# A change to a kernel

A Trainium2 kernel in raw Bass. Each change is traced through the code before it is run; then its result is given, and at the end why.

## The inputs

From the reference program:

~~~python
kernel_name = 'mk_conv_attn_hybrid_d2_conv_nchw128_6d66e5'
~~~

The reference program's inputs, by name, type and shape:

~~~text
x: float32 [8, 128, 56, 56]
L0_conv_offset_w: float32 [18, 128, 3, 3]
L0_conv_offset_b: float32 [18]
L0_conv_conv_w: float32 [128, 128, 3, 3]
L1_attn_Wq: float32 [128, 128]
L1_attn_Wk: float32 [128, 128]
L1_attn_Wv: float32 [128, 128]
L1_ffn_gate_w: float32 [64, 128]
L1_ffn_gate_b: float32 [64]
L1_ffn_weight1: float32 [64, 129, 512]
L1_ffn_weight2: float32 [64, 513, 128]
~~~

## The kernel

This version passes the check below. Parts that the changes do not touch are left out, as marked.

~~~python
from contextlib import ExitStack
import numpy as np
import concourse.bass as bass
from concourse import mybir
F32 = mybir.dt.float32
I32 = mybir.dt.int32
U32 = mybir.dt.uint32
ALU = mybir.AluOpType
ACT = mybir.ActivationFunctionType
AXX = mybir.AxisListType.X
P = 128
B, C, H, W = 8, 128, 56, 56
N = H * W
TILES = -(-N // P)
NP = TILES * P
LAST = N - (TILES - 1) * P
ALL = B * TILES
HP = H + 2
TAPS = 9
E = 64
TOP = 8
# ... lines 22 to 24 left out
CHUNK = 512
PER = CHUNK // P
# ... lines 27 to 33 left out
XW = 64
BLOCK = 2 * XW
PLANE = HP * BLOCK
RING = 5
# ... lines 38 to 42 left out
SLOTS = 32
T1_GROUPS = 4
LAG_S, LAG_V, LAG_T = 6, 7, 8
EXPERTS, WSLOTS = 4, 4
WHALF = EXPERTS * HID
NEG = -3.0e38
# ... lines 49 to 54 stand in the diff
    (1, "E", "vals", -1, 6), (1, "M", "query", -1, 6),
    (2, "L", "turn_xf", -1, 4),
    (3, "E", "logit", -1, 4), (3, "F", "gstat", 1, 0),
    (4, "L", "keys", 0, 0),
    (5, "E", "vals", 0, 0), (5, "M", "chunk", 1, 0), (5, "L", "query", 0, 0),
# ... lines 60 to 80 left out
SHARES = [(k, min(2 * CHUNK, N - k)) for k in range(0, N, 2 * CHUNK)]
# ... lines 82 to 91 left out
def misc_order():
    order = [("gstat", 0, 0)]
# ... lines 94 to 97 left out
    for step in range(END):
# ... lines 99 to 106 left out
    return sum((u[0] in MISC_BY_DVE) == mine for u in MISC_ORDER[:MISC_AT[use] + 1])
MISC_COUNT = {u: misc_count(u) for u in MISC_ORDER}
def chunks_of(i):
    total = (i + 1) * P
    return [(k, min(CHUNK, total - k)) for k in range(0, total, CHUNK)]
def chunks_in(t):
    return len(chunks_of(t % TILES)) if 0 <= t < ALL else 0
# ... lines 114 to 119 stand in the diff
    return [(b + 1, n)] if b + 1 < B and 0 <= n < ROW_GROUPS else []
def inner_rounds(step):
    return range(1, max(chunks_in(step - LAG_V), chunks_in(step - LAG_S) - 2, 2))
def ring_order():
    order = [("gstat", 0, 0)]
    for what, n in FIRST_ORDER:
# ... lines 126 to 131 stand in the diff
        order += misc_at(step, "E")
        order += [("rows", *k) for k in rows_of(step)]
# ... lines 134 to 144 stand in the diff
RING_AT = {u: k for k, u in enumerate(RING_ORDER)}
assert len(RING_AT) == len(RING_ORDER)
def slot(b, i):
    return ((GPI * b + i // PER) * PER + i % PER) % SLOTS
# ... lines 149 to 164 left out
        self.after, self.sem, self.n = after, sem, 0
# ... lines 166 to 169 left out
def hybrid_kernel(nc, x_cm, x_tok, off_w, off_b, conv_w, wq, wk, wv, gate_w, gate_b, w1, w2,
# ... lines 171 to 176 left out
    with ExitStack() as ctx:
# ... lines 178 to 182 left out
        ident = ctx.enter_context(nc.sbuf_tensor("ident", [P, P], F32))
# ... lines 184 to 193 left out
    r, at = k % WSLOTS, slice(k * EXPERTS, (k + 1) * EXPERTS)
# ... lines 195 to 200 left out
def first_part(nc, x_cm, x_tok, off_w, off_b, conv_w, wq, wk, wv, gate_w, gate_b, w1, w2, base, b1_t, b2, pooled, ident, shared, w_in,
               c_base, c_ident, c_mask, c_group, c_sel, pair_table, t2_dram, pm_dram, rz_dram):
    with ExitStack() as ctx:
        def sb(name, shape, dt=F32):
            return ctx.enter_context(nc.sbuf_tensor(name, shape, dt))
        def psum(name):
            return ctx.enter_context(nc.psum_tensor(name, [P, 512], F32))
# ... lines 208 to 213 stand in the diff
        offw_t = sb("offw_t", [P, TAPS, OFF_COLS])
        sel = sb("sel", [P, 18])
# ... lines 216 to 218 left out
        gate_t = sb("gate_t", [P, E])
        xpad = shared[:, 0:HP * XW]
# ... lines 221 to 230 stand in the diff
        g_cols = TAPS * 2 * C
        g = [shared[:, 2 * WHALF + r * g_cols:2 * WHALF + (r + 1) * g_cols].rearrange("p (n c) -> p n c", n=TAPS)
# ... lines 233 to 235 left out
        t1 = sb("t1", [P, T1_GROUPS * PER, C])
        bn_a, mv_a = sb("bn_a", [P, 6]), sb("mv_a", [P, T1_GROUPS * PER, 2])
# ... lines 238 to 259 stand in the diff
        pm_tok = middle[:, 0:TILES * E].rearrange("p (t e) -> p t e", e=E)
        qf, qi, tmp, fx1, eq, om, a = (
# ... lines 262 to 267 left out
        first_image = keys[:, 0:N]
        zero = prob[0:XW, 0:C]
# ... lines 270 to 276 stand in the diff
        x_in = sem("x_in")
# ... lines 278 to 283 left out
        stats_done, affine_done, normalised, indexed = (
            sem("stats_done"), sem("affine_done"), sem("normalised"), sem("indexed"))
        indexed_early = sem("indexed_early")
        rows_tp, rows_ev = sem("rows_tp"), sem("rows_ev")
# ... lines 288 to 293 stand in the diff
        replaced, lexp_done, rz_done, chosen = sem("replaced"), sem("lexp_done"), sem("rz_done"), sem("chosen")
        dve_link = sem("dve_link")
        def filled(after, use):
# ... lines 297 to 305 stand in the diff
            at = slot(b, k0 // P) * P
            return keys[:, at:at + w]
        block = ctx.enter_context(nc.Block())
        @block.sync
        def _(sp):
# ... lines 311 to 320 left out
            for dst, src in ((ident[:], c_ident), (raw_off, off_w.rearrange("o c a k -> o (c a k)")),
                             (group[:], c_group)):
                sp.dma_start(dst, src).then_inc(const_in, 16)
# ... lines 324 to 331 stand in the diff
            for r in range(2):
                for y, j in ((0, 0), (HP - 2, 1), (HP - 1, 0), (HP - 1, 1)):
                    sp.dma_start(cells[r][y * XW:(y + 1) * XW, j], zero).then_inc(border_in, 16)
            def load_tokens(k):
# ... lines 336 to 341 left out
                at, row = k % T1_GROUPS * PER, b * N + gr * CHUNK
# ... lines 343 to 345 left out
                else:
                    sp.dma_start(t1[0:LAST, at, :], x_tok[row:row + LAST]).then_inc(xt_in[k % T1_GROUPS], 16)
# ... lines 348 to 353 left out
            for step in range(END):
                b, s = image_of(step)
                t = step - LAG_T
                if 0 <= t < ALL:
                    tb, i = image_of(t)
# ... lines 359 to 375 left out
                if 0 <= b - 1 < B:
                    if s == LCHOSEN[-1] + 1:
# ... lines 378 to 380 left out
                        sp.dma_start(rz_dram[b - 1], rz[:]).then_inc(rz_out, 16)
# ... lines 382 to 402 left out
        def _(pool):
            after = Waits(pool)
            pool.memset(xpad[:], 0.0).then_inc(zeroed, 1)
            pool.memset(prob[:, 0:C], 0.0).then_inc(zeroed, 1)
            pool.memset(offw_t[:], 0.0).then_inc(zeroed, 1)
# ... lines 408 to 413 stand in the diff
                if t < TURN:
                    after(indexed_early, 1)
                else:
                    after(indexed, b + 1)
# ... lines 418 to 426 left out
        def _(act):
            after = Waits(act)
            def normalise(k, part):
# ... lines 430 to 432 left out
                given = first_image.rearrange("p (y x) -> p y x", x=W)[:, y0:y1, :] if k == 0 else inner
                act.activation(inner, given, ACT.Identity, bias=nb[:, 0:1], scale=rs[:, 0:1]).then_inc(normalised, 1)
            def scale_first(t, p):
# ... lines 436 to 441 left out
                for n in range(3 * p, 3 * p + 3):
                    first = g[t % RING][:, n, 0:C]
                    last = act.activation(first, first, ACT.Copy, scale=wa[:, b % 2, i * TAPS + n:i * TAPS + n + 1])
                last.then_inc(scaled, 1)
            def keep_samples(t, p):
                after(smp_tp, PIECES * t + p + 1)
                act.activation(smp_t[p][:], ring_bank(("smp", t, p))[:, 0:3 * P], ACT.Copy).then_inc(smp_ev, 1)
            def keep_rows(k, n):
# ... lines 450 to 452 left out
                act.activation(rows_out[at % 2][:], ring_bank(("rows", k, n))[:].rearrange("p (i c) -> p i c", c=C),
                               ACT.Copy).then_inc(rows_ev, 1)
# ... lines 455 to 463 stand in the diff
                    return
                filled(after, use)
                if what == "chunk":
                    last = act.activation(offs[:, n % 2 * OFF_W:(n % 2 + 1) * OFF_W], ring_bank(use)[:, 0:OFF_W], ACT.Copy)
                elif what == "keys":
                    w = group_size(n) * P
                    after(scored, CHUNKS_BEFORE[max(b if n else b - 1, 0) * TILES])
# ... lines 471 to 477 stand in the diff
                    if k >= 2:
                        pb, pg = divmod(k - 2, GPI)
                        after(scored, CHUNKS_BEFORE[pb * TILES + pg * PER + group_size(pg)])
                    last = act.activation(qt[k % 2][:, 0:w], ring_bank(use)[:, 0:w], ACT.Copy)
                elif what == "turn_xf":
                    w = group_size(n) * P
                    last = act.activation(xf_t[:, 0:w], ring_bank(use)[:, 0:w], ACT.Copy)
                elif what == "logit":
                    w = min(CHUNK, N - n * CHUNK)
                    after(pm_out, 16 * b)
                    last = act.activation(logit[:, n * CHUNK:n * CHUNK + w], ring_bank(use)[0:E, 0:w], ACT.Identity,
                                          bias=gate_bias[:, 0:1])
# ... lines 490 to 500 left out
            act.activation(offw_t[:, :, 0:18], bank_r[3][:, 0:TAPS * 18].rearrange("p (t k) -> p t k", k=18),
                           ACT.Copy).then_inc(setup_ev, 1)
            for part in range(PARTS):
                normalise(0, part)
            for what, n in FIRST_ORDER:
                if what == "rows":
                    keep_rows(0, n)
                elif what == "setup":
                    after(setup_mm, 2)
                    for r in range(2):
                        act.activation(convw_t[:, 4 * r:4 * r + 4, :], ring_bank(("setup", 0, r))[:].rearrange("p (t o) -> p t o", o=P),
                                       ACT.Copy).then_inc(setup_ev, 1)
                    act.activation(convw_t[:, 8, :], ring_bank(("setup", 0, 2))[:, 0:P], ACT.Copy).then_inc(setup_ev, 1)
                    act.activation(wv_t[:], ring_bank(("setup", 0, 2))[:, P:2 * P], ACT.Copy).then_inc(setup_ev, 1)
                    act.activation(wqk[:], ring_bank(("setup", 0, 2))[:, 2 * P:3 * P], ACT.Copy, scale=SCALE).then_inc(setup_ev, 1)
                    act.activation(gate_t[:], ring_bank(("setup", 0, 2))[:, 3 * P:3 * P + E], ACT.Copy).then_inc(setup_ev, 1)
# ... lines 517 to 520 left out
            for step in range(END):
                b, s = image_of(step)
                v = step - LAG_V
                samples_first = step < ALL and chunks_in(step - LAG_S) == 1
                if samples_first:
                    for p in range(PIECES):
                        keep_samples(step, p)
# ... lines 528 to 540 stand in the diff
                    keep_rows(k, n)
                for use in misc_at(step, "F"):
                    keep_misc(use)
                if 0 <= b - 1 < B:
                    for k, (at, w) in enumerate(SHARES):
                        if s == LEXP[k]:
                            after(replaced, b)
# ... lines 548 to 565 stand in the diff
                    if early and pieces:
                        scale_first(step + 1, pieces.pop(0))
                    if c >= 2 and parts:
                        normalise(b + 1, parts.pop(0))
# ... lines 570 to 576 left out
        def _(dve):
            after = Waits(dve)
            link = Link(after, dve_link)
# ... lines 580 to 652 left out
            def index_rows(k, tiles):
# ... lines 654 to 657 left out
                dve.scalar_tensor_tensor(table_of(idx, k, tiles), qy, float(BLOCK), d, ALU.mult, ALU.add)\
                   .then_inc(indexed_early if tiles == EARLY_TILES else indexed, 1)
# ... lines 660 to 665 left out
            def add_second(t, p):
# ... lines 667 to 670 left out
                for n in range(3 * p, 3 * p + 3):
                    first = g[t % RING][:, n, 0:C]
                    last = dve.scalar_tensor_tensor(first, g[t % RING][:, n, C:],
                                                    wb[:, b % 2, i * TAPS + n:i * TAPS + n + 1], first,
                                                    ALU.mult, ALU.add)
                last.then_inc(sampled, 1)
            def keep_scores(t, c):
# ... lines 678 to 686 stand in the diff
                    return
                filled(after, use)
                if what == "gstat":
                    last = dve.tensor_copy(gstat[:, 0:2], ring_bank(use)[:, 0:2])
                elif what == "turn":
# ... lines 692 to 711 left out
            for p in range(PIECES):
                add_second(0, p)
# ... lines 714 to 725 stand in the diff
                    after(t2_done, t + 1)
                    link(dve.bn_stats(bn_b[:], t2[k % 2][:, j, :]))
                    dve.bn_aggr(mv_b[:, k % 2 * PER + j, :], bn_b[:]).then_inc(stats_b, 1)
                for c in range(min(chunks_in(ts), 3)):
                    keep_scores(ts, c)
                n = step - 1
                if 0 <= n < ALL and (n % TILES % PER == PER - 1 or n % TILES == TILES - 1):
                    nb_, i = image_of(n)
# ... lines 734 to 743 stand in the diff
                    m, k = i % PER + 1, GPI * tb + i // PER
                    at, first = k % 2 * PER, slot(tb, i - m + 1)
                    after(stats_b, t + 1)
                    if tb >= 1 and i >= PER:
                        filled(after, ("pooled", tb - 1, 0))
                    elif tb >= 2:
                        filled(after, ("pooled", tb - 2, 0))
                    y = rsqrt(mv_b[:, at:at + m, 1], m)
                    for j in range(m):
                        dve.tensor_scalar(xf[:, first + j, :], t2[k % 2][:, j, :], mv_b[:, at + j, 0:1], y[:, j:j + 1],
# ... lines 754 to 759 stand in the diff
                    after(xt_in[k % T1_GROUPS], 16 * (k // T1_GROUPS + 1))
                    dve.tensor_tensor(row, ring_bank(("conv", step, 0))[:, 0:P], row, ALU.add).then_inc(t1_done, 1)
# ... lines 762 to 780 stand in the diff
                    if s == STATS_A:
# ... lines 782 to 800 left out
                if 0 <= b - 1 < B:
                    if s == LREPLACE:
                        link(dve.max(top[:], best[:].rearrange("e n k -> e (n k)")))
                        dve.tensor_scalar(lmax[:], top[:, 0:1], -1.0, None, ALU.mult)
                        dve.match_replace(rest, top[:], logit[:, 0:N], NEG).then_inc(replaced, 1)
# ... lines 806 to 810 left out
                    if s == LCHOSEN[-1]:
                        after(rz_out, 16 * (b - 1))
                        link(dve.tensor_reduce(rz[:], zsum[:], AXX, ALU.add))
                        dve.reciprocal(rz[:], rz[:]).then_inc(rz_done, 1)
        @block.tensor
        def _(pe):
            after = Waits(pe)
            def free_ring(use):
                k = RING_AT[use]
                if k >= BANKS:
                    what, t, n = RING_ORDER[k - BANKS]
                    if what == "smp":
                        after(smp_ev, PIECES * t + n + 1)
                    elif what == "rows":
# ... lines 825 to 830 stand in the diff
                        after(setup_ev, (2, 3, 7)[n])
                    elif what != "prob":
                        emptied(after, (what, t, n))
                    else:
                        after(prob_ev, CHUNKS_BEFORE[t] + n + 1)
# ... lines 836 to 842 left out
            def fill_misc(use):
                what, b, n = use
                free_ring(use)
                bank = ring_bank(use)
# ... lines 847 to 849 left out
                elif what == "chunk":
                    after(normalised, PARTS * b + min(8 * n + 8, H - 1) * PARTS // H + 1)
                    rows = xpad[:].rearrange("p (y x) -> p y x", x=XW)
# ... lines 853 to 857 left out
                elif what == "turn":
                    emptied(after, ("chunk", b, min(2 * n + 1, OFF_CHUNKS - 1)))
                    for k in range(min(TURN, TILES - TURN * n)):
                        last = pe.matmul(bank[:, k * 18:(k + 1) * 18], offs[:, k * P:(k + 1) * P], sel[:],
                                         start=True, stop=True)
                elif what == "keys":
# ... lines 864 to 870 stand in the diff
                        last = pe.matmul(bank[:, k * P:(k + 1) * P], key_chunk(b, n * CHUNK + k * P, P), wv_t[:],
                                         start=True, stop=True)
                elif what == "query":
                    w = group_size(n) * P
                    last = pe.matmul(bank[:, 0:w], wqk[:], key_chunk(b, n * CHUNK, w), start=True, stop=True)
# ... lines 876 to 894 left out
                elif what == "turn_pooled":
                    emptied(after, ("pooled", b, 0))
                    last = pe.transpose(bank[:, 0:E], pooled_rows, ident[0:E, 0:E])
                last.then_inc(misc_mm, 1)
            after(const_in, 16 * 3)
            for n in range(TAPS):
                last = pe.transpose(bank_r[3][:, n * 18:(n + 1) * 18],
# ... lines 902 to 908 stand in the diff
                    turn_rows(0, k)
                elif what == "setup":
                    after(weights_in, 16 * 10)
                    first = [ring_bank(("setup", 0, r)) for r in range(3)]
                    for r in range(3):
                        free_ring(("setup", 0, r))
# ... lines 915 to 923 stand in the diff
                    fill_misc((what, 0, k))
            after(setup_ev, 7)
            for step in range(END):
                ts, v = step - LAG_S, step - LAG_V
                b, i = image_of(step)
                def turn_samples(p):
                    use = ("smp", step, p)
                    bank = ring_bank(use)
# ... lines 932 to 945 left out
                def scores(c):
                    tb, ti = image_of(ts)
                    k0, w = chunks_of(ti)[c]
# ... lines 949 to 954 stand in the diff
                    use = ("prob", v, c)
                    k0, w = chunks_of(v % TILES)[c]
                    after(exp_done, v + 1)
                    free_ring(use)
# ... lines 959 to 964 stand in the diff
                    q = CHUNKS_BEFORE[v] + c
                    after(prob_ev, q + 1)
                    if c == 0:
                        emptied(after, ("vals", tb, ti // PER))
# ... lines 969 to 978 stand in the diff
                for c in range(min(chunks_in(ts), 3)):
# ... lines 980 to 984 left out
                if step < ALL:
                    products(0)
# ... lines 987 to 1001 stand in the diff
                    if c - 1 < chunks_in(v):
                        attend(c - 1)
                    if c == 1:
                        for use in misc_at(step, "M"):
# ... lines 1006 to 1011 stand in the diff
    G = EXPERTS
# ... lines 1013 to 1016 left out
    PAIRS = B // 2
    CH = [(k, min(CHUNK, N - k)) for k in range(0, N, CHUNK)]
# ... lines 1019 to 1025 left out
    with ExitStack() as ctx:
        def sb(name, shape):
            return ctx.enter_context(nc.sbuf_tensor(name, shape, F32))
        def psum(name):
            return ctx.enter_context(nc.psum_tensor(name, [P, 512], F32))
        def sem(name):
            return ctx.enter_context(nc.semaphore(name))
# ... lines 1033 to 1036 left out
        rz = sb("rz_all", [P, PAIRS])
# ... lines 1038 to 1052 left out
        turned, biased = sem("turned"), sem("biased")
# ... lines 1054 to 1101 left out
        def _(act):
            act.wait_ge(padded, 1)
            act.wait_ge(padded_d, 1)
            act.activation(pooled_t[:, :, 0:B].rearrange("p e b -> p b e"), pooled[:], ACT.Copy).then_inc(pooled_ev, 1)
# ... lines 1106 to 1116 left out
            def keep_turned(units):
                for n in units:
                    if n % 2:
                        b, j = divmod(n, UNITS)
                        k0, w = CH[j]
                        act.wait_ge(res_tp, n + 1)
                        act.activation(res[:, b, k0:k0 + w], bank_q[1][:, 0:w], ACT.Copy).then_inc(res_a, 1)
            for k in range(ROUNDS + 3):
                if k < ROUNDS:
                    act.wait_ge(first_mm, k + 1)
                    if k >= 2:
                        act.wait_ge(turned, k - 1)
                    act.activation(hsb[k % 2][:], bank_h[k % 2][:], ACT.Copy).then_inc(first_ev, 1)
# ... lines 1130 to 1147 left out
        def _(dve):
            dve.memset(pooled_t[:, E // 2:, :], 0.0).then_inc(padded_d, 1)
            def keep_turned(units):
                for n in units:
                    if n % 2 == 0:
                        b, j = divmod(n, UNITS)
                        k0, w = CH[j]
                        dve.wait_ge(res_tp, n + 1)
                        dve.tensor_copy(res[:, b, k0:k0 + w], bank_q[0][:, 0:w]).then_inc(res_d, 1)
            for k in range(ROUNDS + 2):
                keep_turned(part_of_round(k, 0))
                t, y = k - 1, k - 2
                if 0 <= t < ROUNDS:
                    dve.wait_ge(turned, t + 1)
                    if t >= 2:
                        dve.wait_ge(gelued, t - 1)
                    bias = b1_t[:, t * G:(t + 1) * G, :].rearrange("p e j -> p j e")
# ... lines 1165 to 1185 left out
            for n in range(B * UNITS):
                q, h = divmod(n, 2)
                p, j = divmod(q, UNITS)
                k0, w = CH[j]
                piece = res[:, 2 * p + h, k0:k0 + w]
                dve.wait_ge(spreaded, n + 1)
                dve.tensor_tensor(piece, bank_r[n % 8][:, 0:w], piece, ALU.add).then_inc(added, 1)
        @block.tensor
        def _(pe):
            pe.wait_ge(pooled_ev, 1)
            def first(k):
# ... lines 1197 to 1203 left out
            def turn(k):
# ... lines 1205 to 1210 left out
                last.then_inc(turned, 1)
# ... lines 1212 to 1221 left out
            def turn_tokens(units):
                for n in units:
                    b, j = divmod(n, UNITS)
                    piece = 2 * b + (j >= HALF)
                    k0, w = CH[j]
# ... lines 1227 to 1247 left out
            for n in range(B * UNITS):
                q, h = divmod(n, 2)
                p, j = divmod(q, UNITS)
                k0, w = CH[j]
# ... lines 1252 to 1261 left out
def shape_constants():
    pixel = np.arange(TILES * P).reshape(TILES, P).T
    inside = pixel < N
    y = np.where(inside, pixel // W + 1, 1)
    x = np.where(inside, pixel % W + 1, 1)
# ... lines 1267 to 1273 stand in the diff
            ((of[:, None] == of[None, :]) * (GROUPS / C * XW / W)).astype(np.float32), sel]
def kernel(**inputs):
# ... lines 1276 to 1279 left out
    given = [x.reshape(B, C, N), np.ascontiguousarray(x.transpose(0, 2, 3, 1)).reshape(B * N, C)]
    given += [np.ascontiguousarray(inputs[n]) for n in _WEIGHTS] + shape_constants()
    arrays, args = {}, []
    for i, a in enumerate(given):
        arrays[f"in_{i}_dram"] = a
        args.append(nc.dram_tensor(f"in_{i}_dram", a.shape, mybir.dt.from_np(a.dtype), kind="ExternalInput").ap())
    args.append(nc.dram_tensor("out_dram", (B, C, N), F32, kind="ExternalOutput").ap())
# ... lines 1287 to 1289 left out
~~~

## The check

Each version is built for the chip and then run in the instruction-level simulator with its race detector on. The run must end, and the outputs must be finite and agree with the reference within bounds. A version can fail by a data race, a semaphore race, a deadlock, NaN or inf, wrong values, a read of memory that it has not written, or a refusal by the build. The simulator fills memory that was never written with NaN and refuses most reads of bytes that still belong to an earlier tile. The race detector takes semaphore waits and drains, with what follows from them, as order. Queue order serves between TensorE's matmuls and transposes, except in the row-tile case below; on another engine it does not order a compute instruction's write after an earlier compute instruction's read, whatever the distance. It also counts as data races, when nothing orders them, two engines on one PSUM bank and 32-partition quadrant, reads included; two matmuls from different row tiles of one tiling mode into one bank and quadrant; and two Pool instructions in which different Q7 cores both read or both write the same 16 partitions, the cores being counted from each operand's start partition. A wait on an engine's compute instruction covers its earlier compute instructions. Most reads of SBUF or PSUM bytes last written under another tensor's name are refused, padding included.

## Change 1, to the kernel above

~~~diff
--- before.py
+++ after.py
@@ -49,6 +49,9 @@
 EPS = 1e-5
 RSQRT_GUESS = float(0x5f3759df)
 MIDDLE = 12 * P
+BLK = 32
+BLKS = P // BLK
+WIDE = frozenset(range(4, TILES))
 END = ALL + 16
 MISC = (
     (0, "E", "vals", -1, 5), (0, "M", "query", -1, 5), (0, "L", "keys", -1, 6),
@@ -114,6 +117,10 @@
 CHUNKS_BEFORE = [0]
 for _t in range(ALL):
     CHUNKS_BEFORE.append(CHUNKS_BEFORE[-1] + chunks_in(_t))
+def is_wide(t):
+    return 0 <= t < ALL and t % TILES in WIDE
+def wide_before(t):
+    return sum(is_wide(u) for u in range(t))
 def rows_of(step):
     b, s = divmod(step, TILES)
     n = s - ROWS_STEP
@@ -126,6 +133,8 @@
         order += [("setup", 0, r) for r in range(3)] if what == "setup" else [(what, 0, n)]
     for step in range(END):
         ts, v = step - LAG_S, step - LAG_V
+        if is_wide(v):
+            order.append(("back", v, 0))
         if step < ALL:
             order += [("smp", step, p) for p in range(PIECES)]
         order += [("score", ts, c) for c in range(min(chunks_in(ts), 3))]
@@ -134,11 +143,14 @@
         if step < ALL:
             order.append(("conv", step, 0))
         order += misc_at(step, "F")
-        order += [("prob", v, c) for c in range(min(chunks_in(v), 2))]
+        turned = 0 if is_wide(v) else chunks_in(v)
+        order += [("prob", v, c) for c in range(min(turned, 2))]
         for c in inner_rounds(step):
-            order += [("prob", v, c + 1)] if c + 1 < chunks_in(v) else []
+            order += [("prob", v, c + 1)] if c + 1 < turned else []
             order += [("score", ts, c + 2)] if c + 2 < chunks_in(ts) else []
             order += misc_at(step, "M") if c == 1 else []
+        if is_wide(ts):
+            order.append(("cross", ts, 0))
         order += misc_at(step, "L")
     return order
 RING_ORDER = ring_order()
@@ -208,6 +220,7 @@
         def sem(name):
             return ctx.enter_context(nc.semaphore(name))
         mask = sb("mask", [P, CHUNK + P])
+        mask_wide = mask[:, CHUNK:].rearrange("p (b k) -> p b k", b=BLKS)
         group = sb("group", [P, P])
         off_bias = sb("off_bias", [P, 18])
         gate_bias = sb("gate_bias", [E, 1])
@@ -221,10 +234,8 @@
         offs = sb("offs", [P, 2 * OFF_W])
         pos_all = sb("pos", [P, TILES, 18])
         bn_x = offs[:, 0:OFF_CHUNKS * 6].rearrange("p (a k) -> p a k", k=6)
-        mv_x = sb("mv_x", [P, 2])
-        gstat = sb("gstat", [P, 4])
-        nb = sb("nb", [P, 1])
-        rs = sb("rs", [P, 1])
+        norm = sb("norm", [P, 8])
+        mv_x, gstat, nb, rs = norm[:, 0:2], norm[:, 2:6], norm[:, 6:7], norm[:, 7:8]
         wa = sb("wa", [P, 2, TILES * TAPS])
         wb = sb("wb", [P, 2, TILES * TAPS])
         idx = sb("idx", [P, 2, TILES * TAPS], U32)
@@ -238,22 +249,21 @@
         bn_b, mv_b = sb("bn_b", [P, 6]), sb("mv_b", [P, 2 * PER, 2])
         ln = sb("ln", [P, 5, PER])
         keys = sb("keys", [P, SLOTS * P])
-        vals = sb("vals", [P, SLOTS, P])
+        vals = sb("vals", [P, SLOTS, P + 1])
         qt = [sb(f"qt{r}", [P, CHUNK]) for r in range(2)]
         prob = sb("prob", [P, 2 * NP - P])
-        cmax = [sb(f"cmax{r}", [P, 8]) for r in range(2)]
-        nmax = [sb(f"nmax{r}", [P, 1]) for r in range(2)]
-        total = [sb(f"total{r}", [P, 1]) for r in range(2)]
+        cmax = [sb(f"cmax{r}", [P, 7, BLKS]) for r in range(2)]
+        nmax = [sb(f"nmax{r}", [P, BLKS]) for r in range(2)]
+        wmax, neg = sb("wmax", [P, BLKS]), sb("neg", [BLKS, BLK])
         inv_total = sb("inv_total", [P, 1])
         prob_t = [sb(f"prob_t{r}", [P, CHUNK]) for r in range(3)]
         t2 = [sb(f"t2_{r}", [P, PER, C]) for r in range(2)]
         xf = sb("xf", [P, SLOTS, C])
         xf_t = sb("xf_t", [P, CHUNK])
         logit = sb("logit", [E, NP])
-        lmax = sb("lmax", [E, 1])
-        zsum = sb("zsum", [E, len(SHARES)])
-        rz = sb("rz", [E, 1])
-        top = sb("top", [E, TOP])
+        route = sb("route", [E, 2 + len(SHARES) + TOP])
+        lmax, rz = route[:, 0:1], route[:, 1:2]
+        zsum, top = route[:, 2:2 + len(SHARES)], route[:, 2 + len(SHARES):]
         best = sb("best", [E, GPI, TOP])
         middle = prob[:, MIDDLE:MIDDLE + N]
         rest = middle[0:E, :]
@@ -270,7 +280,7 @@
         cells = [t.rearrange("(q j) c -> q j c", j=2) for t in pair_table]
         bank_r = [psum(f"bank_r{r}") for r in range(BANKS)]
         bank_o = psum("bank_o")
-        attn_ps = bank_o[:, 0:P]
+        attn_ps, total = bank_o[:, 0:P], bank_o[:, P:P + 1]
         const_in, weights_in, late_in = sem("const_in"), sem("weights_in"), sem("late_in")
         zeroed, border_in = sem("zeroed"), sem("border_in")
         setup_mm, setup_ev = sem("setup_mm"), sem("setup_ev")
@@ -288,6 +298,8 @@
         scaled, sampled, smp_tp, smp_ev = sem("scaled"), sem("sampled"), sem("smp_tp"), sem("smp_ev")
         conv_done, t1_done, stats_a, xn_done = sem("conv_done"), sem("t1_done"), sem("stats_a"), sem("xn_done")
         scored, score_ev, max_done, exp_done = sem("scored"), sem("score_ev"), sem("max_done"), sem("exp_done")
+        score_copied, wide_max, cross_mm, crossed, back_mm = (
+            sem("score_copied"), sem("wide_max"), sem("cross_mm"), sem("crossed"), sem("back_mm"))
         prob_tp, prob_ev = sem("prob_tp"), sem("prob_ev")
         attended, t2_done, stats_b, xf_done = sem("attended"), sem("t2_done"), sem("stats_b"), sem("xf_done")
         misc_mm, misc_ev_a, misc_ev_d = sem("misc_mm"), sem("misc_ev_a"), sem("misc_ev_d")
@@ -297,9 +309,15 @@
             after(misc_mm, MISC_AT[use] + 1)
         def emptied(after, use):
             after(misc_ev_d if use[0] in MISC_BY_DVE else misc_ev_a, MISC_COUNT[use])
+        def prob_start(t):
+            return 0 if t % 2 == 0 else 2 * NP - P - (t % TILES + 1) * P
         def prob_at(t, k0, w):
-            start = 0 if t % 2 == 0 else 2 * NP - P - (t % TILES + 1) * P
-            return prob[:, start + k0:start + k0 + w]
+            return prob[:, prob_start(t) + k0:prob_start(t) + k0 + w]
+        def prob_blocks(t, k0, w):
+            start, n = prob_start(t), t % TILES + 1
+            return prob[:, start:start + n * P].rearrange("p (b k) -> p b k", b=BLKS)[:, :, k0 // BLKS:(k0 + w) // BLKS]
+        def wide_scores_before(t):
+            return sum(chunks_in(u) for u in range(t) if is_wide(u))
         def ring_bank(use):
             return bank_r[RING_AT[use] % BANKS]
         def key_chunk(b, k0, w):
@@ -324,8 +342,8 @@
             for dst, src in ((sel[:], c_sel), (off_bias[:], off_b.unsqueeze(0).broadcast_to([P, 18])),
                              (base, c_base.rearrange("p (t k) -> p t k", k=18)),
                              (raw_conv, conv_w.rearrange("o c a k -> o (c a k)")),
-                             (vals[:, 0, :], wq), (vals[:, 1, :], wk), (vals[:, 2, :], wv),
-                             (vals[0:E, 3, :], gate_w), (mask[:], c_mask),
+                             (vals[:, 0, 0:P], wq), (vals[:, 1, 0:P], wk), (vals[:, 2, 0:P], wv),
+                             (vals[0:E, 3, 0:P], gate_w), (mask[:], c_mask),
                              (gate_bias[:], gate_b.rearrange("(e a) -> e a", a=1))):
                 sp.dma_start(dst, src).then_inc(weights_in, 16)
             after(zeroed, 6)
@@ -408,6 +426,7 @@
             pool.memset(offs[:], 0.0).then_inc(zeroed, 1)
             pool.memset(t1[:], 0.0).then_inc(zeroed, 1)
             pool.memset(logit[:], 0.0).then_inc(zeroed, 1)
+            pool.memset(vals[:, :, P:], 1.0).then_inc(zeroed, 1)
             after(border_in, 16 * 8)
             for t in range(ALL):
                 b, i = image_of(t)
@@ -455,9 +474,22 @@
             def keep_prob(t, c):
                 w = chunks_of(t % TILES)[c][1]
                 q = CHUNKS_BEFORE[t] + c
-                after(prob_tp, q + 1)
+                after(prob_tp, q + 1 - wide_scores_before(t))
                 act.activation(prob_t[q % 3][:, 0:w], ring_bank(("prob", t, c))[:, 0:w], ACT.Copy)\
                    .then_inc(prob_ev, 1)
+            def copy_scores(t, c):
+                if not is_wide(t):
+                    return
+                k0, w = chunks_of(t % TILES)[c]
+                q = CHUNKS_BEFORE[t] + c
+                after(score_ev, q + 1)
+                if c == 0:
+                    after(prob_ev, CHUNKS_BEFORE[max(t - 1, 0)])
+                if t % TILES >= MIDDLE // P:
+                    after(indexed, min(t // TILES + 2, B))
+                act.activation(prob_blocks(t, k0, w),
+                               ring_bank(("score", t, c))[:, 0:w].rearrange("p (b k) -> p b k", b=BLKS), ACT.Copy)\
+                   .then_inc(score_copied, 1)
             def keep_misc(use):
                 what, b, n = use
                 if what in MISC_BY_DVE:
@@ -471,7 +503,7 @@
                     last = act.activation(key_chunk(b, n * CHUNK, w), ring_bank(use)[:, 0:w], ACT.Copy)
                 elif what == "vals":
                     at, m = slot(b, n * PER), group_size(n)
-                    last = act.activation(vals[:, at:at + m, :],
+                    last = act.activation(vals[:, at:at + m, 0:P],
                                           ring_bank(use)[:, 0:m * P].rearrange("p (t c) -> p t c", c=P), ACT.Copy)
                 elif what == "query":
                     w, k = group_size(n) * P, GPI * b + n
@@ -528,13 +560,20 @@
                 if 0 <= v < ALL:
                     r = v % 2
                     after(max_done, v + 1)
-                    after(t2_done, v - 1)
-                    row = prob_at(v, 0, (v % TILES + 1) * P)
-                    act.activation(row, row, ACT.Exp, bias=nmax[r][:, 0:1], accum_out=total[r][:, 0:1])\
-                       .then_inc(exp_done, 1)
+                    if is_wide(v):
+                        after(score_copied, wide_scores_before(v + 1))
+                        rows = prob_blocks(v, 0, (v % TILES + 1) * P)
+                        for k in range(BLKS):
+                            last = act.activation(rows[:, k, :], rows[:, k, :], ACT.Exp, bias=nmax[r][:, k:k + 1])
+                    else:
+                        row = prob_at(v, 0, (v % TILES + 1) * P)
+                        last = act.activation(row, row, ACT.Exp, bias=nmax[r][:, 0:1])
+                    last.then_inc(exp_done, 1)
                 if step < ALL and not samples_first:
                     for p in range(PIECES):
                         keep_samples(step, p)
+                for c in range(min(chunks_in(step - LAG_S), 3)):
+                    copy_scores(step - LAG_S, c)
                 for use in misc_at(step, "E"):
                     keep_misc(use)
                 for k, n in rows_of(step):
@@ -548,18 +587,21 @@
                             after(rz_done, b - 1)
                             act.activation(logit[:, at:at + w], logit[:, at:at + w], ACT.Exp, bias=lmax[:, 0:1],
                                            accum_out=zsum[:, k:k + 1]).then_inc(lexp_done, 1)
-                if chunks_in(v):
+                turned = 0 if is_wide(v) else chunks_in(v)
+                if turned:
                     keep_prob(v, 0)
                 parts = list(range(PARTS)) if s == NORMALISE and b + 1 < B else []
                 early = chunks_in(v) >= 3
                 pieces = list(range(PIECES)) if step + 1 < ALL else []
                 while pieces and not early:
                     scale_first(step + 1, pieces.pop(0))
-                if chunks_in(v) >= 2:
+                if turned >= 2:
                     keep_prob(v, 1)
                 for c in inner_rounds(step):
-                    if c + 1 < chunks_in(v):
+                    if c + 1 < turned:
                         keep_prob(v, c + 1)
+                    if c + 2 < chunks_in(step - LAG_S):
+                        copy_scores(step - LAG_S, c + 2)
                     if c == 1:
                         for use in misc_at(step, "M"):
                             keep_misc(use)
@@ -678,9 +720,24 @@
                 k0, w = chunks_of(t % TILES)[c]
                 q = CHUNKS_BEFORE[t] + c
                 after(scored, q + 1)
-                m = mask[:, CHUNK + P - w:] if c == chunks_in(t) - 1 else mask[:, 0:w]
+                if is_wide(t):
+                    bank = ring_bank(("score", t, c))[:, 0:w].rearrange("p (b k) -> p b k", b=BLKS)
+                    if c == chunks_in(t) - 1:
+                        link(dve.tensor_tensor(bank[:, :, w // BLKS - BLK:], bank[:, :, w // BLKS - BLK:], mask_wide, ALU.add))
+                    dve.tensor_reduce(cmax[t % 2][:, c, :], bank, AXX, ALU.max).then_inc(score_ev, 1)
+                    return
+                m = mask[:, CHUNK - w:CHUNK] if c == chunks_in(t) - 1 else mask[:, 0:1].broadcast_to([P, w])
                 dve.tensor_tensor_reduce(prob_at(t, k0, w), ring_bank(("score", t, c))[:, 0:w], m, 1.0, NEG, ALU.add, ALU.max,
-                                         cmax[t % 2][:, c:c + 1]).then_inc(score_ev, 1)
+                                         cmax[t % 2][:, c, 0:1]).then_inc(score_ev, 1)
+            def turn_blocks(t, c):
+                k0, w = chunks_of(t % TILES)[c]
+                q = CHUNKS_BEFORE[t] + c
+                after(exp_done, t + 1)
+                after(attended, q - 2)
+                if c == 0 and not is_wide(t - 1):
+                    after(prob_ev, q)
+                dve.transpose(prob_t[q % 3][:, 0:w].rearrange("p (j b q) -> p b j q", b=BLKS, q=BLK),
+                              prob_blocks(t, k0, w).rearrange("p b (j k) -> p b j k", k=BLK)).then_inc(prob_ev, 1)
             def keep_misc(use):
                 what, b, n = use
                 if what not in MISC_BY_DVE:
@@ -714,12 +771,15 @@
             for step in range(END):
                 b, s = image_of(step)
                 ts, v, t = step - LAG_S, step - LAG_V, step - LAG_T
+                if is_wide(v):
+                    after(back_mm, wide_before(v + 1))
+                    after(exp_done, v - 1)
+                    dve.tensor_copy(nmax[v % 2][:], ring_bank(("back", v, 0))[:, 0:BLKS]).then_inc(max_done, 1)
                 if 0 <= t < ALL:
                     tb, i = image_of(t)
                     k, j = GPI * tb + i // PER, i % PER
-                    after(exp_done, t + 1)
-                    link(dve.reciprocal(inv_total[:], total[t % 2][:]))
-                    after(attended, t + 1)
+                    after(attended, CHUNKS_BEFORE[t + 1])
+                    link(dve.reciprocal(inv_total[:], total))
                     after(t2_out[k % 2], 16 * (k // 2))
                     dve.scalar_tensor_tensor(t2[k % 2][:, j, :], attn_ps, inv_total[:, 0:1], t1[:, t1_slot(t), :],
                                              ALU.mult, ALU.add).then_inc(t2_done, 1)
@@ -734,10 +794,10 @@
                     m = i % PER + 1
                     at, first = t1_slot(n - m + 1), slot(nb_, i - m + 1)
                     after(stats_a, n + 1)
-                    after(attended, (nb_ if i >= PER else nb_ - 1) * TILES)
+                    after(attended, CHUNKS_BEFORE[max(nb_ if i >= PER else nb_ - 1, 0) * TILES])
                     y = rsqrt(mv_a[:, at:at + m, 1], m)
                     for j in range(m):
-                        dve.tensor_scalar(vals[:, first + j, :], t1[:, at + j, :], mv_a[:, at + j, 0:1], y[:, j:j + 1],
+                        dve.tensor_scalar(vals[:, first + j, 0:P], t1[:, at + j, :], mv_a[:, at + j, 0:1], y[:, j:j + 1],
                                           ALU.subtract, ALU.mult).then_inc(xn_done, 1)
                 if 0 <= t < ALL and (t % TILES % PER == PER - 1 or t % TILES == TILES - 1):
                     tb, i = image_of(t)
@@ -754,6 +814,9 @@
                                           ALU.subtract, ALU.mult).then_inc(xf_done, 1)
                 for use in misc_at(step, "E") + misc_at(step, "F"):
                     keep_misc(use)
+                blocks = list(range(chunks_in(v))) if is_wide(v) else []
+                if blocks:
+                    turn_blocks(v, blocks.pop(0))
                 if step < ALL:
                     k, row = GPI * b + s // PER, t1[:, t1_slot(step), :]
                     after(conv_done, step + 1)
@@ -762,19 +825,33 @@
                     after(t1_done, step + 1)
                     link(dve.bn_stats(bn_a[:], row))
                     dve.bn_aggr(mv_a[:, t1_slot(step), :], bn_a[:]).then_inc(stats_a, 1)
+                if blocks:
+                    turn_blocks(v, blocks.pop(0))
                 pieces = list(range(PIECES)) if step + 1 < ALL else []
                 for c in inner_rounds(step):
+                    if blocks:
+                        turn_blocks(v, blocks.pop(0))
                     if c + 2 < chunks_in(ts):
                         keep_scores(ts, c + 2)
                     if chunks_in(v) >= 4 and c >= 2 and pieces:
                         add_second(step + 1, pieces.pop(0))
                 if 0 <= ts < ALL:
                     after(score_ev, CHUNKS_BEFORE[ts + 1])
-                    after(exp_done, ts - 1)
-                    dve.tensor_reduce(nmax[ts % 2][:, 0:1], cmax[ts % 2][:, 0:chunks_in(ts)], AXX, ALU.max,
-                                      negate=True).then_inc(max_done, 1)
+                    given = cmax[ts % 2][:, 0:chunks_in(ts), :].rearrange("p c b -> p b c")
+                    if is_wide(ts):
+                        after(cross_mm, wide_before(ts))
+                        dve.tensor_reduce(wmax[:], given, AXX, ALU.max).then_inc(wide_max, 1)
+                    else:
+                        after(exp_done, ts - 1)
+                        dve.tensor_reduce(nmax[ts % 2][:, 0:1], given[:, 0, :], AXX, ALU.max, negate=True)\
+                           .then_inc(max_done, 1)
                 for p in pieces:
                     add_second(step + 1, p)
+                if is_wide(ts):
+                    after(cross_mm, wide_before(ts + 1))
+                    after(back_mm, wide_before(ts))
+                    dve.tensor_reduce(neg[:], ring_bank(("cross", ts, 0))[0:BLKS, 0:P].rearrange("b (i q) -> b q i", i=BLKS),
+                                      AXX, ALU.max, negate=True).then_inc(crossed, 1)
                 for use in misc_at(step, "M") + misc_at(step, "L"):
                     keep_misc(use)
                 if b + 1 < B:
@@ -825,6 +902,12 @@
                         after(rows_ev, ROW_GROUPS * t + n + 1)
                     elif what == "score":
                         after(score_ev, CHUNKS_BEFORE[t] + n + 1)
+                        if is_wide(t):
+                            after(score_copied, wide_scores_before(t) + n + 1)
+                    elif what == "cross":
+                        after(crossed, wide_before(t + 1))
+                    elif what == "back":
+                        after(max_done, t + 1)
                     elif what == "conv":
                         after(t1_done, t + 1)
                     elif what == "setup":
@@ -864,7 +947,7 @@
                     at, m = slot(b, n * PER), group_size(n)
                     after(xn_done, b * TILES + n * PER + m)
                     for k in range(m):
-                        last = pe.transpose(bank[:, k * P:(k + 1) * P], vals[:, at + k, :], ident[:])
+                        last = pe.transpose(bank[:, k * P:(k + 1) * P], vals[:, at + k, 0:P], ident[:])
                 elif what == "vals":
                     emptied(after, ("keys", b, n))
                     for k in range(group_size(n)):
@@ -902,7 +985,7 @@
                                     raw_off.rearrange("o (c t) -> o c t", t=TAPS)[:, :, n], ident[0:18, 0:18])
             last.then_inc(setup_mm, 1)
             fill_misc(("gstat", 0, 0))
-            after(zeroed, 6)
+            after(zeroed, 7)
             after(setup_ev, 1)
             for what, k in FIRST_ORDER:
                 if what == "rows":
@@ -915,9 +998,9 @@
                     for n in range(TAPS):
                         pe.transpose(first[n // 4][:, n % 4 * P:(n % 4 + 1) * P],
                                      raw_conv.rearrange("o (c t) -> o c t", t=TAPS)[:, :, n], ident[:])
-                    pe.transpose(first[2][:, P:2 * P], vals[:, 2, :], ident[:])
-                    pe.matmul(first[2][:, 2 * P:3 * P], vals[:, 0, :], vals[:, 1, :], start=True, stop=True)
-                    pe.transpose(first[2][:, 3 * P:3 * P + E], vals[0:E, 3, :], ident[0:E, 0:E]).then_inc(setup_mm, 1)
+                    pe.transpose(first[2][:, P:2 * P], vals[:, 2, 0:P], ident[:])
+                    pe.matmul(first[2][:, 2 * P:3 * P], vals[:, 0, 0:P], vals[:, 1, 0:P], start=True, stop=True)
+                    pe.transpose(first[2][:, 3 * P:3 * P + E], vals[0:E, 3, 0:P], ident[0:E, 0:E]).then_inc(setup_mm, 1)
                 else:
                     if what == "turn":
                         after(weights_in, 16 * 10)
@@ -949,6 +1032,15 @@
                     emptied(after, ("query", tb, ti // PER))
                     free_ring(("score", ts, c))
                     k, at = GPI * tb + ti // PER, ti % PER * P
+                    if is_wide(ts):
+                        bank, cols = ring_bank(("score", ts, c)), w // BLKS
+                        sets = key_chunk(tb, k0, w).rearrange("p (j i k) -> p i j k", i=BLKS, k=BLK)
+                        for n in range(BLKS):
+                            for m in range(BLKS):
+                                last = pe.matmul(bank[m * BLK:(m + 1) * BLK, n * cols:(n + 1) * cols].rearrange("q (j k) -> q j k", k=BLK),
+                                                 qt[k % 2][:, at + n * BLK:at + (n + 1) * BLK], sets[:, m], start=True, stop=True)
+                        last.then_inc(scored, 1)
+                        return
                     pe.matmul(ring_bank(("score", ts, c))[:, 0:w], qt[k % 2][:, at:at + P], key_chunk(tb, k0, w),
                               start=True, stop=True).then_inc(scored, 1)
                 def turn_prob(c):
@@ -959,6 +1051,18 @@
                     for n in range(w // P):
                         last = pe.transpose(ring_bank(use)[:, n * P:(n + 1) * P], prob_at(v, k0 + n * P, P), ident[:])
                     last.then_inc(prob_tp, 1)
+                def cross():
+                    free_ring(("cross", ts, 0))
+                    after(wide_max, wide_before(ts + 1))
+                    pe.transpose(ring_bank(("cross", ts, 0))[0:BLKS, 0:P], wmax[:], ident[:]).then_inc(cross_mm, 1)
+                def back():
+                    use = ("back", v, 0)
+                    free_ring(use)
+                    after(crossed, wide_before(v + 1))
+                    for m in range(BLKS):
+                        last = pe.matmul(ring_bank(use)[m * BLK:(m + 1) * BLK, 0:BLKS], neg[:], ident[0:BLKS, 0:BLKS],
+                                         start=True, stop=True)
+                    last.then_inc(back_mm, 1)
                 def attend(c):
                     tb, ti = image_of(v)
                     k0, w = chunks_of(ti)[c]
@@ -969,10 +1073,11 @@
                         after(t2_done, v)
                     for n in range(w // P):
                         at = k0 // P + n
-                        last = pe.matmul(attn_ps, prob_t[q % 3][:, n * P:(n + 1) * P], vals[:, slot(tb, at), :],
+                        last = pe.matmul(bank_o[:, 0:P + 1], prob_t[q % 3][:, n * P:(n + 1) * P], vals[:, slot(tb, at), :],
                                          start=(at == 0), stop=(at == ti))
-                    if c == chunks_in(v) - 1:
-                        last.then_inc(attended, 1)
+                    last.then_inc(attended, 1)
+                if is_wide(v):
+                    back()
                 if step < ALL:
                     for p in range(PIECES):
                         turn_samples(p)
@@ -987,15 +1092,16 @@
                     products(1)
                 for use in misc_at(step, "F"):
                     fill_misc(use)
-                if chunks_in(v):
+                turned = 0 if is_wide(v) else chunks_in(v)
+                if turned:
                     turn_prob(0)
                 if step < ALL:
                     products(2)
-                if chunks_in(v) >= 2:
+                if turned >= 2:
                     turn_prob(1)
                 rounds = inner_rounds(step)
                 for c in rounds:
-                    if c + 1 < chunks_in(v):
+                    if c + 1 < turned:
                         turn_prob(c + 1)
                     if c + 2 < chunks_in(ts):
                         scores(c + 2)
@@ -1006,6 +1112,8 @@
                             fill_misc(use)
                 if rounds.stop - 1 < chunks_in(v):
                     attend(rounds.stop - 1)
+                if is_wide(ts):
+                    cross()
                 for use in misc_at(step, "L"):
                     fill_misc(use)
 def second_part(nc, w1, w2, b1_t, b2, pooled, ident, shared, w_in, t2_dram, pm_dram, rz_dram, o_dram, out):
@@ -1267,7 +1375,10 @@
     tap = np.arange(TAPS)
     base = np.concatenate([y[:, :, None] + (tap // 3 - 1), x[:, :, None] + (tap % 3 - 1)], axis=2)
     mask = np.zeros((P, CHUNK + P), np.float32)
-    mask[:, CHUNK:] = np.where(np.arange(P)[None, :] > np.arange(P)[:, None], NEG, 0.0)
+    row, col = np.arange(P)[:, None], np.arange(P)[None, :]
+    mask[:, CHUNK - P:CHUNK] = np.where(col > row, NEG, 0.0)
+    key, query = row // BLK * BLK + col % BLK, col // BLK * BLK + row % BLK
+    mask[:, CHUNK:] = np.where(key > query, NEG, 0.0)
     of = np.arange(P) // (C // GROUPS)
     sel = (np.arange(P)[:, None] % OFF_COLS == np.arange(18)[None, :]).astype(np.float32)
     return [base.reshape(P, TILES * 18).astype(np.float32), np.eye(P, dtype=np.float32), mask,
~~~

### Trace

1. The diff, in order.
- Constants: BLK=32, BLKS=4, WIDE = tiles 4..24; `is_wide`, `wide_before`.
- Ring order: "back" first in a step, "cross" before misc "L", "prob" only for non-wide tiles.
- SBUF: `mask_wide`; `norm` and `route` pack small tensors; `vals` becomes [P,32,129]; `cmax` [P,7,4], `nmax` [P,4], `wmax`, `neg`; `total` moves to bank_o column 128.
- Semaphores: five added; `attended` now counts chunks; `zeroed` reaches 7.
- SP and Pool: wq/wk/wv/gate loads go to columns 0:P; a memset of 1.0 fills column P.
- ACT: `copy_scores`; exp per block; `keep_prob` only for non-wide tiles.
- DVE: wide branch of `keep_scores`, `turn_blocks`, the `nmax` copy, `wmax` and `neg`.
- PE: wide `scores`, `cross`, `back`, `attend` with N=129.
- Host mask rebuilt.

2. Does the wide score layout agree with its mask? The matmul writes `bank[m*BLK:(m+1)*BLK, n*cols:(n+1)*cols]` from query block n and `sets[:, m]`. Partition m*32+q, column n*cols+j*32+k therefore holds query n*32+q against key j*128+m*32+k. The last chunk masks `w // BLKS - BLK:` of each block, the diagonal tile. For w=128 that is 0:32, for w=512 it is 96:128. The host gives key = row//32*32+col%32 and query = col//32*32+row%32, the same indices. It fits.

3. Are sixteen matmuls with `start=True` into one bank harmful? The Trainium skill's PSUM page says that the first-matmul flag clears written-bits of the bank in the written quadrants, not data, and nothing accumulates here. Each has K=128, so there is one row tile; outputs start at 0/32/64/96, legal column tiles. Width is at most 4*128=512 floats, one bank.

4. Non-wide mask: the triangle now sits at 384:512 and the slice is `CHUNK - w:CHUNK`. Tile 0 takes 384:512, tile 3 takes 0:512. Non-wide tiles have one chunk, so the broadcast arm never runs. Values hold.

5. Is the query maximum complete? The reduce over [P,4,cols] gives `cmax[:, c, :]`; `wmax` is [(m,q), n]. `cross` turns it to [n,(m q)], and "b (i q) -> b q i" reduces over m with negate. `back` multiplies `neg` [4,32] by a 4x4 identity into all four quadrants, giving [q,n] in each. Exp on block k uses `nmax[:, k:k+1]`. A block with all its keys masked still has the query's true maximum, so its exp is 0 and not NaN.

6. Transposition: `prob_blocks` has n*32 columns per block; chunk k0 starts at k0//4, since BLKS is 4. For tile 24, chunk 6 (k0=3072, w=128) takes 768:800 of 800. The transpose takes (m q; b j k) to partition m*32+k, column j*128+b*32+q, which is key by query for the tile. The skill's VectorE page limits this transpose to 32x32 blocks, exactly the use made. Whether the builder takes three free dimensions is not printed against it; each innermost run is 32.

7. Row sum: column P of `vals` is 1.0 from Pool; PE waits `zeroed, 7` before anything attends. The DMA, DVE and ACT writers all use 0:P, so the ones survive. `reciprocal` reads bank_o after `attended, CHUNKS_BEFORE[t + 1]`, and PE's next tile waits `t2_done, v`. Removing exp's old `t2_done` wait removes only protection of the old `total`.

8. Does `prob` get overwritten early? Wide t is copied by ACT at step t+6. At c==0 it waits `prob_ev, CHUNKS_BEFORE[t-1]`, all chunks through t-2. Tiles 23 and 24 take 24+25=49 blocks of 128, the 6272 columns of the buffer, so neighbours do not overlap. For t=25 (tile 0, non-wide) DVE writes where t=23 lay: it waits `scored`, PE reached that after attending t=23, which waited `prob_ev`. That closes the DVE read-then-write without queue order. The `middle` overlap begins at tile 12; ACT's `score_ev` wait covers earlier DVE work and `indexed, b+2` covers the next image's indices.

9. `prob_ev` has two incrementing engines. Can a wait be met by the wrong one? Into wide t=4, DVE waits `prob_ev, q` with q=4. Out at t=25, ACT waits `prob_tp`; PE had already waited for every DVE count of t=24 in `attend`. The increments are totally ordered. `prob_tp` subtracts `wide_scores_before(t)`, right for four non-wide chunks an image.

10. `prob_t[q % 3]` reuse: q-3 must be attended, a count of q-2, as written. `cmax` reuse: keep_scores(t) waits `scored`; PE passed `cross` of t-2, which waited `wide_max`, or for a non-wide t-2 passed its exp chain. `neg` waits the previous `back_mm`, `wmax` the previous `cross_mm`, `nmax` waits `exp_done, v-1`. Each closes.

11. Bank sharing: ACT copies after `score_ev`, while PE refills only after `score_ev` and `score_copied`. `cross` is freed by `crossed`, `back` by `max_done`. DVE's masked add is linked before its reduce, so read-after-write is kept. `max_done` order at the seam: t=24 at the start of step 31, t=25 later in step 31, t=4 at step 11 after t=3 at step 9.

12. Deadlock? Step order for tile v: `crossed` (DVE, previous step), back (PE), nmax copy (DVE), exp (ACT), turn_blocks (DVE), attend (PE). In round c DVE turns block c+1, needing attend(c-2), which PE issues in round c-1 after scores(c+1); DVE kept that in round c-1 too. At a full step the ring runs back, three smp, three scores, conv, four more scores, cross, with misc uses between; a score seven uses after the first needs the first score copied, issued by ACT before its rounds. Could `cross` reuse a misc "M" bank that DVE empties only after waiting `cross_mm`? Six uses would have to lie between; at most three scores follow M, so four M entries on one step would be needed. The printed schedule rows have at most one M each; the rest is left out. No cycle shows.

13. Space: vals +128 bytes, cmax about +160 to +192, neg +128, wmax and nmax a little, less the packed tensors and old totals: a few hundred bytes a partition. The full total cannot be formed. Hidden `attended` waits would be weaker, but DVE waits the full per-tile count each step anyway.

14. Forecast: no fault follows from the printed lines. The riskiest new access is ACT's score copy over `prob`, closed by `after(prob_ev, CHUNKS_BEFORE[max(t - 1, 0)])` with `score_ev`. Remaining doubt lies in the transpose operand, space, and left-out misc rows. A pass is expected.

Verdict before the run: it passes the check (chance of passing: 77 in 100).

### Result

The version passed the check. It also gave the right result on a Trainium2 chip.

## Why change 1 passed

A near version failed with a data race:

~~~text
RaceCondition: Single-core race (core 0)
READ(prob) without proper synchronization with prior op WRITE(prob) which is Activation instruction #639, but this READ is only synchronized with Activation instructions through #638.
Prior Instruction I-7124 : ACT Activation wait:S[score_ev]>=91 out=[dt.float32@prob_set+768:[[6272, 128], [800, 4], [1, 32]]] in=[dt.float32@bank_r5_set:[[512, 128], [1, 128]], 0, 1, 0] func=ActivationFunctionType.Copy  update:S[score_copied]++1
[cut]
~~~

From that version to this one:

~~~diff
--- before.py
+++ after.py
@@ -475,5 +475,5 @@
                 w = chunks_of(t % TILES)[c][1]
                 q = CHUNKS_BEFORE[t] + c
-                after(prob_tp, q + 1)
+                after(prob_tp, q + 1 - wide_scores_before(t))
                 act.activation(prob_t[q % 3][:, 0:w], ring_bank(("prob", t, c))[:, 0:w], ACT.Copy)\
                    .then_inc(prob_ev, 1)
@@ -562,4 +562,5 @@
                     after(max_done, v + 1)
                     if is_wide(v):
+                        after(score_copied, wide_scores_before(v + 1))
                         rows = prob_blocks(v, 0, (v % TILES + 1) * P)
                         for k in range(BLKS):
~~~

For wide tiles DVE no longer writes scores into `prob`. ACT's `copy_scores` does, and ACT's own exp later reads those columns in place. The wait that was there, `after(max_done, v + 1)`, does not cover the copy. Its chain runs from `score_ev` through `wide_max`, `cross_mm`, `crossed` and `back_mm`, and for tile 24 none of these follows the last `score_copied`. Ring reuse covers some copies, because `free_ring` waits `score_copied` before PE refills a score bank, but it need not cover a tile's last one.

The near version lacked `after(score_copied, wide_scores_before(v + 1))`. Its message names a copy waiting `score_ev` >= 91 and writing `prob` at +768 with block stride 800: chunk 6 of tile 24, the last chunk of image 0. The read was ordered only through Activation #638, one short. The reader is not named; likely it is that tile's first exp. With the line, tile 24 waits for 87 copies, 91 less the four non-wide chunks, so its last copy is included. The other line that differs, the `prob_tp` wait, mends a separate fault that this message does not report: without the subtraction tile 25 would wait for a count of 92, while PE raises `prob_tp` only four times an image.

The deciding rule is the checker's: off TensorE a read needs a wait or a drain that covers the write, even on one engine. The Trainium skill's VectorE page likewise reports stale same-engine reads, a ScalarE accumulator output among them. Whether the missing wait would corrupt results on a chip was not run.

The trace in hindsight. The forecast was right. Steps 8 to 12 carried the pass through `prob` reuse, the counters and the bank order. The hazard that the near version exposes was not closed: no step asks what orders ACT's exp after ACT's copy, and `after(score_copied, wide_scores_before(v + 1))` is never quoted. Step 12 lists the chain into exp without the copy, and step 14 names only the write over old data. Step 12 rested on left-out schedule rows for the "M" entries and step 13 on an unformed space total. The result settles both, and step 6's doubt whether the transpose operand is accepted.

To carry over. When a producer moves onto the engine that already consumes the buffer, check that the consumer waits on the producer's new semaphore up to its last increment, since the old chain of waits may bypass the new write.
